# Column filters moved ahead of the split into high and low parts, with the work shared anew among Pool, Activation and Vector engines

A Trainium2 kernel in raw Bass, reviewed for correctness before it was run.

## The reference

~~~python
import numpy as np
import jax
import jax.numpy as jnp
def _softmax(x, axis=-1):
    return jax.nn.softmax(x, axis=axis)
def _gelu(x):
    return jax.nn.gelu(x, approximate=True)
def _silu(x):
    return jax.nn.silu(x)
def _sigmoid(x):
    return jax.nn.sigmoid(x)
def _layernorm(x, axis=-1, eps=1e-5):
    m = jnp.mean(x, axis=axis, keepdims=True)
    v = jnp.var(x, axis=axis, keepdims=True)
    return (x - m) / jnp.sqrt(v + eps)
def _scatter_add(tgt, idx, src, axis=0):
    return tgt.at[idx].add(src)
def _segment_sum(src, seg, n):
    return jax.ops.segment_sum(src, seg, n)
kernel_name = 'mk_conv_seq_d2_conv_nchw16_4f304d'
def setup_inputs(seed: int = 0):
    np.random.seed(seed)
    _w = jnp.asarray
    def _rec_inputs():
        import jax
        import jax.numpy as jnp
        _gk = jax.random.key(seed)
        x = 0.0002103 + 1 * jax.random.normal(jax.random.fold_in(_gk, 1), (8, 16, 512, 512), jnp.float32)
        return x
    x = _rec_inputs()
    def _L0_conv_setup():
        import jax, jax.numpy as jnp
        import numpy as np
        SOBEL_X = jnp.array([[-1.0, 0.0, 1.0], [-2.0, 0.0, 2.0], [-1.0, 0.0, 1.0]], dtype=jnp.float32) / 8.0
        SOBEL_Y = jnp.array([[-1.0, -2.0, -1.0], [0.0, 0.0, 0.0], [1.0, 2.0, 1.0]], dtype=jnp.float32) / 8.0
        TIME_STEPS = 10
        DT = 0.01
        EPS = 1e-06
        def _dwconv(u, k2d):
            C = u.shape[1]
            k = jnp.broadcast_to(k2d[None, None], (C, 1, 3, 3))
            return jax.lax.conv_general_dilated(u, k, window_strides=(1, 1), padding=((1, 1), (1, 1)), dimension_numbers=('NCHW', 'OIHW', 'NCHW'), feature_group_count=C)
        def _derivs(u):
            ux = _dwconv(u, SOBEL_X)
            uy = _dwconv(u, SOBEL_Y)
            uxx = _dwconv(ux, SOBEL_X)
            uxy = _dwconv(ux, SOBEL_Y)
            uyy = _dwconv(uy, SOBEL_Y)
            c = lambda t: jnp.clip(t, -10.0, 10.0)
            return (c(ux), c(uy), c(uxx), c(uxy), c(uyy))
        key = jax.random.key(seed)
        x = jax.random.normal(key, (8, 16, 512, 512), dtype=jnp.float32)
        return {'x': x, 'alpha_param': jnp.float32(0.1), 'beta_param': jnp.float32(0.01)}
    _L0_conv_all = _L0_conv_setup()
    _L0_conv_in = {k: v for k, v in _L0_conv_all.items() if k in ('alpha_param', 'beta_param', )}
    del _L0_conv_all
    def _L1_conv_setup():
        import jax, jax.numpy as jnp
        import numpy as np
        SOBEL_X = jnp.array([[-1.0, 0.0, 1.0], [-2.0, 0.0, 2.0], [-1.0, 0.0, 1.0]], dtype=jnp.float32) / 8.0
        SOBEL_Y = jnp.array([[-1.0, -2.0, -1.0], [0.0, 0.0, 0.0], [1.0, 2.0, 1.0]], dtype=jnp.float32) / 8.0
        TIME_STEPS = 10
        DT = 0.01
        EPS = 1e-06
        def _dwconv(u, k2d):
            C = u.shape[1]
            k = jnp.broadcast_to(k2d[None, None], (C, 1, 3, 3))
            return jax.lax.conv_general_dilated(u, k, window_strides=(1, 1), padding=((1, 1), (1, 1)), dimension_numbers=('NCHW', 'OIHW', 'NCHW'), feature_group_count=C)
        def _derivs(u):
            ux = _dwconv(u, SOBEL_X)
            uy = _dwconv(u, SOBEL_Y)
            uxx = _dwconv(ux, SOBEL_X)
            uxy = _dwconv(ux, SOBEL_Y)
            uyy = _dwconv(uy, SOBEL_Y)
            c = lambda t: jnp.clip(t, -10.0, 10.0)
            return (c(ux), c(uy), c(uxx), c(uxy), c(uyy))
        key = jax.random.key(seed)
        x = jax.random.normal(key, (8, 16, 512, 512), dtype=jnp.float32)
        return {'x': x, 'alpha_param': jnp.float32(0.1), 'beta_param': jnp.float32(0.01)}
    _L1_conv_all = _L1_conv_setup()
    _L1_conv_in = {k: v for k, v in _L1_conv_all.items() if k in ('alpha_param', 'beta_param', )}
    del _L1_conv_all
    return {
        "x": x,
        "L0_conv_alpha_param": _L0_conv_in["alpha_param"],
        "L0_conv_beta_param": _L0_conv_in["beta_param"],
        "L1_conv_alpha_param": _L1_conv_in["alpha_param"],
        "L1_conv_beta_param": _L1_conv_in["beta_param"],
    }
def reference(x, L0_conv_alpha_param, L0_conv_beta_param, L1_conv_alpha_param, L1_conv_beta_param):
    import jax
    import jax.numpy as jnp
    def _L0_conv_ref(x, alpha_param, beta_param):
        import jax, jax.numpy as jnp
        import numpy as np
        SOBEL_X = jnp.array([[-1.0, 0.0, 1.0], [-2.0, 0.0, 2.0], [-1.0, 0.0, 1.0]], dtype=jnp.float32) / 8.0
        SOBEL_Y = jnp.array([[-1.0, -2.0, -1.0], [0.0, 0.0, 0.0], [1.0, 2.0, 1.0]], dtype=jnp.float32) / 8.0
        TIME_STEPS = 10
        DT = 0.01
        EPS = 1e-06
        def _dwconv(u, k2d):
            C = u.shape[1]
            k = jnp.broadcast_to(k2d[None, None], (C, 1, 3, 3))
            return jax.lax.conv_general_dilated(u, k, window_strides=(1, 1), padding=((1, 1), (1, 1)), dimension_numbers=('NCHW', 'OIHW', 'NCHW'), feature_group_count=C)
        def _derivs(u):
            ux = _dwconv(u, SOBEL_X)
            uy = _dwconv(u, SOBEL_Y)
            uxx = _dwconv(ux, SOBEL_X)
            uxy = _dwconv(ux, SOBEL_Y)
            uyy = _dwconv(uy, SOBEL_Y)
            c = lambda t: jnp.clip(t, -10.0, 10.0)
            return (c(ux), c(uy), c(uxx), c(uxy), c(uyy))
        alpha = jnp.abs(alpha_param)
        beta = jnp.abs(beta_param)
        def step(u, _):
            ux, uy, uxx, uxy, uyy = _derivs(u)
            g2 = ux * ux + uy * uy
            denK = jnp.maximum(1.0 + g2, EPS)
            K = jnp.clip((uxx * uyy - uxy * uxy) / (denK * denK + EPS), -5.0, 5.0)
            denH = jnp.sqrt(1.0 + g2 + EPS)
            H = ((1.0 + uy * uy) * uxx - 2.0 * ux * uy * uxy + (1.0 + ux * ux) * uyy) / (2.0 * denH ** 3 + EPS)
            H = jnp.clip(H, -5.0, 5.0)
            diff = jnp.clip(alpha * K + beta * H, -1.0, 1.0)
            u = u + DT * diff
            u = jnp.pad(u[:, :, 1:-1, 1:-1], ((0, 0), (0, 0), (1, 1), (1, 1)), mode='edge')
            return (u, None)
        u, _ = jax.lax.scan(step, x, None, length=TIME_STEPS)
        return 0.7 * u + 0.3 * x
    def _L1_conv_ref(x, alpha_param, beta_param):
        import jax, jax.numpy as jnp
        import numpy as np
        SOBEL_X = jnp.array([[-1.0, 0.0, 1.0], [-2.0, 0.0, 2.0], [-1.0, 0.0, 1.0]], dtype=jnp.float32) / 8.0
        SOBEL_Y = jnp.array([[-1.0, -2.0, -1.0], [0.0, 0.0, 0.0], [1.0, 2.0, 1.0]], dtype=jnp.float32) / 8.0
        TIME_STEPS = 10
        DT = 0.01
        EPS = 1e-06
        def _dwconv(u, k2d):
            C = u.shape[1]
            k = jnp.broadcast_to(k2d[None, None], (C, 1, 3, 3))
            return jax.lax.conv_general_dilated(u, k, window_strides=(1, 1), padding=((1, 1), (1, 1)), dimension_numbers=('NCHW', 'OIHW', 'NCHW'), feature_group_count=C)
        def _derivs(u):
            ux = _dwconv(u, SOBEL_X)
            uy = _dwconv(u, SOBEL_Y)
            uxx = _dwconv(ux, SOBEL_X)
            uxy = _dwconv(ux, SOBEL_Y)
            uyy = _dwconv(uy, SOBEL_Y)
            c = lambda t: jnp.clip(t, -10.0, 10.0)
            return (c(ux), c(uy), c(uxx), c(uxy), c(uyy))
        alpha = jnp.abs(alpha_param)
        beta = jnp.abs(beta_param)
        def step(u, _):
            ux, uy, uxx, uxy, uyy = _derivs(u)
            g2 = ux * ux + uy * uy
            denK = jnp.maximum(1.0 + g2, EPS)
            K = jnp.clip((uxx * uyy - uxy * uxy) / (denK * denK + EPS), -5.0, 5.0)
            denH = jnp.sqrt(1.0 + g2 + EPS)
            H = ((1.0 + uy * uy) * uxx - 2.0 * ux * uy * uxy + (1.0 + ux * ux) * uyy) / (2.0 * denH ** 3 + EPS)
            H = jnp.clip(H, -5.0, 5.0)
            diff = jnp.clip(alpha * K + beta * H, -1.0, 1.0)
            u = u + DT * diff
            u = jnp.pad(u[:, :, 1:-1, 1:-1], ((0, 0), (0, 0), (1, 1), (1, 1)), mode='edge')
            return (u, None)
        u, _ = jax.lax.scan(step, x, None, length=TIME_STEPS)
        return 0.7 * u + 0.3 * x
    def _gn(v, G=8, eps=1e-5):
        B_, C_, H_, W_ = v.shape
        g = v.reshape(B_, G, C_ // G, H_, W_)
        m = jnp.mean(g, axis=(2, 3, 4), keepdims=True)
        s = jnp.var(g, axis=(2, 3, 4), keepdims=True)
        return ((g - m) / jnp.sqrt(s + eps)).reshape(v.shape)
    def _ln_c(v, eps=1e-6):
        m = jnp.mean(v, axis=1, keepdims=True)
        s = jnp.var(v, axis=1, keepdims=True)
        return (v - m) / jnp.sqrt(s + eps)
    def _ln_t(v, eps=1e-5):
        m = jnp.mean(v, axis=-1, keepdims=True)
        s = jnp.var(v, axis=-1, keepdims=True)
        return (v - m) / jnp.sqrt(s + eps)
    def _to_tokens(v):
        B_, C_, H_, W_ = v.shape
        return v.reshape(B_, C_, H_ * W_).transpose(0, 2, 1)
    def _from_tokens(t, like):
        B_, C_, H_, W_ = like.shape
        return t.transpose(0, 2, 1).reshape(B_, C_, H_, W_)
    x = _L0_conv_ref(x, L0_conv_alpha_param, L0_conv_beta_param)
    x = _L1_conv_ref(x, L1_conv_alpha_param, L1_conv_beta_param)
    return x
_drawn_inputs = setup_inputs
def setup_inputs(seed=0):
    import zlib
    import numpy as np
    out = dict(_drawn_inputs(seed))
    spreads = {}
    factors = {}
    for name, (base, spread) in spreads.items():
        noise = np.random.default_rng([zlib.crc32(name.encode()), seed]).standard_normal(out[name].shape)
        drawn = base * np.exp(spread * noise) if base else spread * noise
        out[name] = jnp.asarray(drawn.astype(out[name].dtype))
    for name, factor in factors.items():
        out[name] = (out[name] * factor).astype(out[name].dtype)
    return out
~~~

## The kernel before

This version passed the check below.

~~~python
from contextlib import ExitStack
import concourse.bass as bass
from concourse import mybir
ALU = mybir.AluOpType
ACT = mybir.ActivationFunctionType
F32 = mybir.dt.float32
F32R = mybir.dt.float32r
I32 = mybir.dt.int32
AX = mybir.AxisListType
P = 128
IMAGES = 8
STRIDE = 124
CLASSES = 4
TAIL_ROWS = P // IMAGES
UNIT = 3
PAD = 2
STEPS = 10
LAYERS = 2
DT = 0.01
EPS = 1e-6
LN2 = 0.6931471805599453
SAFE_MAX = 9.7
SMOOTH = {-1: 1, 0: 2, 1: 1}
SLOPE = {-1: -1, 1: 1}
SMOOTH2 = {-2: 1, -1: 4, 0: 6, 1: 4, 2: 1}
SMOOTH_SLOPE = {-2: -1, -1: -2, 1: 2, 2: 1}
SLOPE2 = {-2: 1, 0: -2, 2: 1}
FIELDS = {
    "b": (SLOPE, SMOOTH, 1 / 8),
    "r": (SLOPE2, SMOOTH2, 1 / 64),
    "a": (SMOOTH, SLOPE, 1 / 8),
    "q": (SMOOTH_SLOPE, SMOOTH_SLOPE, 1 / 64),
    "p": (SMOOTH2, SLOPE2, 1 / 64),
}
BANDS = [(f, w) for f, (_, cols, _) in FIELDS.items() for w in sorted(set(cols.values()))]
def curvature_flow(nc, x, alphas, betas, out):
    n_images, rows, cols = x.shape
    groups = n_images // IMAGES
    slots = CLASSES * IMAGES + 1
    tail = slots - 1
    units = slots // UNIT
    layer_units = units * STEPS
    width = cols + 2 * PAD
    tail_row = STRIDE * CLASSES
    assert slots % UNIT == 0 and units % 2 == 1 and layer_units % 2 == 0
    assert tail_row + TAIL_ROWS == rows and n_images % IMAGES == 0
    saved = nc.dram_tensor("layer_input", (P, slots, cols), F32).ap()
    with ExitStack() as ctx:
        def sb(name, shape, dt=F32):
            return ctx.enter_context(nc.sbuf_tensor(name, shape, dt))
        def sem(name):
            return ctx.enter_context(nc.semaphore(name))
        U = sb("state", [P, slots, width])
        HI = [sb(f"state_hi{i}", [P, UNIT, width], F32R) for i in range(2)]
        LO = [sb(f"state_lo{i}", [P, UNIT, width], F32R) for i in range(2)]
        W = sb("bands", [P, 2, len(BANDS), P], F32R)
        base = sb("bases", [P, 2, len(FIELDS), P])
        kinds = ["bs", "bb", "rs", "aa", "qq", "g", "rk"]
        work = sb("work", [P, 2 * len(kinds) * UNIT, cols])
        buf = {k: [work[:, (2 * i + h) * UNIT:(2 * i + h + 1) * UNIT, :] for h in range(2)]
               for i, k in enumerate(kinds)}
        BS, BB, RS, AA, QQ, G, RK = (buf[k] for k in kinds)
        stage = work[:, 0:slots, :]
        params = sb("params", [P, 4])
        factor = sb("factors", [P, LAYERS, 6])
        cur = sb("factors_of_layer", [P, 6])
        peak = sb("peaks", [P, CLASSES + 1])
        peak_all = sb("peaks_of_all_rows", [P, CLASSES + 1])
        peak1 = sb("peak", [P, 1])
        clip_flag = sb("clip_flag", [P, 1], I32)
        def bank(name):
            return ctx.enter_context(nc.psum_tensor(name, [P, cols], F32))
        PB, PR = [bank("ps_b")] * 2, [bank("ps_r")] * 2
        PA, PQ, PP = ([bank(f"ps_{f}{i}") for i in range(2)] for f in "aqp")
        PS = {"b": PB, "r": PR, "a": PA, "q": PQ, "p": PP}
        zeroed = sem("zeroed")
        based = sem("based")
        banded = sem("banded")
        params_in = sem("params_in")
        setup = sem("setup")
        loading = sem("loading")
        loaded = sem("loaded")
        peaked = sem("peaked")
        peak_reduced = sem("peak_reduced")
        flag_made = sem("flag_made")
        factors_set = sem("factors_set")
        staging = sem("staging")
        staged = sem("staged")
        scaled = sem("scaled")
        blended = sem("blended")
        storing = sem("storing")
        state_saved = sem("state_saved")
        hi_made = sem("hi_made")
        split_made = sem("split_made")
        ready = {f: sem(f"{f}_ready") for f in FIELDS}
        clipped = sem("clipped")
        b_read, r_read = sem("b_read"), sem("r_read")
        a_squared, q_squared = sem("a_squared"), sem("q_squared")
        a_read, q_read, p_read = sem("a_read"), sem("q_read"), sem("p_read")
        g_made = sem("g_made")
        t1_made, t2_made = sem("t1_made"), sem("t2_made")
        k_numer = sem("k_numer")
        d_squared, k_logged, k_recip = sem("d_squared"), sem("k_logged"), sem("k_recip")
        h_logged, h_powered, h_logged2, h_recip = (sem(n) for n in ("h_logged", "h_powered", "h_logged2", "h_recip"))
        h_sum1, h_numer = sem("h_sum1"), sem("h_numer")
        k_scaled, k_clipped = sem("k_scaled"), sem("k_clipped")
        h_scaled, h_clipped = sem("h_scaled"), sem("h_clipped")
        d_summed, d_clipped = sem("d_summed"), sem("d_clipped")
        added, updated = sem("added"), sem("updated")
        moving = sem("moving")
        exchanged = sem("exchanged")
        SPLIT0 = 4
        BANK1, BANK2 = 1, 2
        BUF = 2
        EXCH = units - 3
        block = ctx.enter_context(nc.Block())
        @block.sync
        def _(sp):
            for n, v in enumerate([*alphas, *betas]):
                sp.dma_start(params[:, n:n + 1], v.partition_broadcast(P)).then_inc(params_in, 16)
            sp.sem_inc(exchanged, EXCH)
            sp.sem_inc(state_saved, 1)
            sp.wait_ge(zeroed, 2)
            def exchange(m, s0):
                n = 0
                def move(dst, src):
                    nonlocal n
                    sp.dma_start(dst, src).then_inc(moving, 16)
                    n += 1
                if m < 3:
                    k = min(UNIT, IMAGES - UNIT * m)
                    move(U[0:1, s0:s0 + k, :], U[1:2, s0:s0 + k, :])
                if m == 2:
                    move(U[126:128, 0:1, :], U[2:4, IMAGES:IMAGES + 1, :])
                if m >= 3:
                    k = min(UNIT, tail - UNIT * m)
                    up = s0 - IMAGES
                    move(U[126:128, bass.ds(up, k), :], U[2:4, bass.ds(s0, k), :])
                    down = s0 - 1
                    move(U[0:2, bass.ds(down, UNIT), :], U[124:126, bass.ds(down - IMAGES, UNIT), :])
                if m == units - 1:
                    for i in range(IMAGES):
                        t0, s = TAIL_ROWS * i, tail - IMAGES + i
                        move(U[t0:t0 + 2, tail, :], U[124:126, s, :])
                        move(U[126:128, s, :], U[t0 + 2:t0 + 4, tail, :])
                    move(U[TAIL_ROWS - 1:P:TAIL_ROWS, tail, :], U[TAIL_ROWS - 2:P:TAIL_ROWS, tail, :])
                sp.wait_ge(moving, 16 * n)
                sp.sem_clear(moving)
                sp.sem_inc(exchanged, 1)
            def all_steps(layer_no):
                with sp.Fori(0, STEPS) as step:
                    first = layer_no * layer_units + step * units
                    for m in range(3):
                        sp.wait_ge(updated, first + (m + 1 + BUF))
                        exchange(m, UNIT * m)
                    with sp.Fori(3, units - 1) as m:
                        sp.wait_ge(updated, first + m + (1 + BUF))
                        exchange(3, m * UNIT)
                    sp.wait_ge(updated, first + (units + BUF))
                    exchange(units - 1, UNIT * (units - 1))
            with sp.Fori(0, groups) as g:
                im0 = g * IMAGES
                def image_rows(dst, src, own):
                    pairs = []
                    for c in range(CLASSES):
                        lo, hi = (0 if c == 0 else 2, P - 2) if own else (0, P)
                        pairs.append((dst[lo:hi, c * IMAGES:(c + 1) * IMAGES, :],
                                      src[bass.ds(im0, IMAGES), c * STRIDE + lo:c * STRIDE + hi, :].rearrange("i r c -> r i c")))
                    lo = 2 if own else 0
                    for i in range(IMAGES):
                        pairs.append((dst[TAIL_ROWS * i + lo:TAIL_ROWS * (i + 1), tail, :],
                                      src[im0 + i, tail_row + lo:rows, :]))
                    return pairs
                data = U[:, :, PAD:PAD + cols]
                pairs = image_rows(data, x, False)
                for a, b in pairs:
                    sp.dma_start(a, b).then_inc(loading, 16)
                sp.wait_ge(loading, 16 * len(pairs))
                sp.sem_clear(loading)
                sp.sem_inc(loaded, 1)
                for layer in range(LAYERS):
                    all_steps(g * LAYERS + layer)
                    pairs = image_rows(stage, x, False) if layer == 0 else [(stage, saved)]
                    for a, b in pairs:
                        sp.dma_start(a, b).then_inc(staging, 16)
                    sp.wait_ge(staging, 16 * len(pairs))
                    sp.sem_clear(staging)
                    sp.sem_inc(staged, 1)
                    sp.wait_ge(blended, (g * LAYERS + layer) * (CLASSES + 1) + (CLASSES + 2))
                    pairs = [(saved, data)] if layer == 0 else [(b, a) for a, b in image_rows(data, out, True)]
                    for a, b in pairs:
                        sp.dma_start(a, b).then_inc(storing, 16)
                    sp.wait_ge(storing, 16 * len(pairs))
                    sp.sem_clear(storing)
                    sp.sem_inc(state_saved, 1)
        @block.gpsimd
        def _(pool):
            pool.memset(U[:, :, 0:PAD], 0.0).then_inc(zeroed, 1)
            pool.memset(U[:, :, PAD + cols:width], 0.0).then_inc(zeroed, 1)
            pool.wait_ge(zeroed, 2)
            pool.sem_inc(k_numer, BUF)
            pool.sem_inc(updated, BUF)
            count = 0
            def chain(ins):
                nonlocal count
                ins.then_inc(based, 1)
                count += 1
                pool.wait_ge(based, count)
            for f, (taps, _, scale) in enumerate(FIELDS.values()):
                m = base[:, 0, f, :]
                chain(pool.memset(m, 0.0))
                for d, tap in taps.items():
                    chain(pool.affine_select(out=m, in_=m, compare_op=ALU.not_equal, fill=tap * scale, base=-d,
                                             pattern=[[-1, P]], channel_multiplier=1))
                blocks = base[:, 1, f, :].rearrange("p (b c) -> p b c", b=IMAGES)
                chain(pool.affine_select(out=blocks, in_=m.rearrange("p (b c) -> p b c", b=IMAGES),
                                         compare_op=ALU.is_ge, fill=0.0, base=0,
                                         pattern=[[-TAIL_ROWS, IMAGES], [0, TAIL_ROWS]], channel_multiplier=1))
                chain(pool.affine_select(out=blocks, in_=blocks,
                                         compare_op=ALU.is_ge, fill=0.0, base=TAIL_ROWS - 1,
                                         pattern=[[TAIL_ROWS, IMAGES], [0, TAIL_ROWS]], channel_multiplier=-1))
            def slots_of(k):
                return (k % units) * UNIT
            def split(n, h):
                s = slots_of(n)
                u = U[:, bass.ds(s, UNIT), :]
                pool.wait_ge(exchanged, n + 1)
                pool.wait_ge(ready["p"], n * UNIT + (SPLIT0 - UNIT))
                pool.tensor_copy(HI[h][:], u).then_inc(hi_made, 1)
                pool.wait_ge(hi_made, n + 1)
                pool.tensor_tensor(LO[h][:], u, HI[h][:].bitcast(F32), ALU.subtract).then_inc(split_made, 1)
            def k_numerator(n, h):
                pool.wait_ge(p_read, n * UNIT + (UNIT + BANK2))
                pool.tensor_tensor(RS[h], RS[h], QQ[h], ALU.subtract).then_inc(k_numer, 1)
            def update(n, h):
                s = slots_of(n)
                inner = U[:, bass.ds(s, UNIT), PAD + 1:PAD + cols - 1]
                pool.wait_ge(d_clipped, n + 1)
                pool.tensor_tensor(inner, inner, RK[h][:, :, 1:cols - 1], ALU.add).then_inc(added, 1)
                pool.wait_ge(added, n + 1)
                pool.tensor_copy(U[:, bass.ds(s, UNIT), PAD:PAD + cols:cols - 1],
                                 U[:, bass.ds(s, UNIT), PAD + 1:PAD + cols - 1:cols - 3]).then_inc(updated, 1)
            with pool.Fori(0, groups) as g:
                pool.wait_ge(loaded, g + 1)
                pool.wait_ge(peaked, (g + 1) * (CLASSES + 1))
                pool.partition_all_reduce(peak_all[:], peak[:], P, bass.bass_isa.ReduceOp.max).then_inc(peak_reduced, 1)
                with pool.Fori(0, LAYERS) as layer:
                    n0 = (g * LAYERS + layer) * layer_units
                    pool.wait_ge(blended, (g * LAYERS + layer) * (CLASSES + 1) + 1)
                    split(n0, 0)
                    split(n0 + 1, 1)
                    k_numerator(n0, 0)
                    split(n0 + 2, 0)
                    pool.wait_ge(state_saved, g * LAYERS + layer + 1)
                    with pool.Fori(n0 + 2, n0 + (layer_units - 2), 2) as k:
                        for h in range(2):
                            k_numerator(k + (h - 1), 1 - h)
                            update(k + (h - 2), h)
                            split(k + (h + 1), 1 - h)
                    k = n0 + layer_units
                    k_numerator(k - 3, 1)
                    update(k - 4, 0)
                    split(k - 1, 1)
                    k_numerator(k - 2, 0)
                    update(k - 3, 1)
                    k_numerator(k - 1, 1)
                    update(k - 2, 0)
                    update(k - 1, 1)
        @block.tensor
        def _(pe):
            pe.wait_ge(banded, 2)
            pe.sem_inc(ready["p"], SPLIT0)
            bank_free = {"b": b_read, "r": r_read, "a": a_read, "q": q_read, "p": p_read}
            def unit(n, h, last):
                pe.wait_ge(split_made, n + 1)
                for j in range(UNIT):
                    kind = 1 if last and j == UNIT - 1 else 0
                    t = n * UNIT + j
                    half = (h + j) % 2
                    for f, (_, taps, _) in FIELDS.items():
                        pe.wait_ge(bank_free[f], t + 1)
                        ps = PS[f][half]
                        parts = [(d, w, part[h]) for d, w in taps.items() for part in (HI, LO)]
                        for i, (d, w, part) in enumerate(parts):
                            mm = pe.matmul(ps[:], W[:, kind, BANDS.index((f, w)), :],
                                           part[:, j, PAD + d:PAD + d + cols],
                                           start=(i == 0), stop=(i == len(parts) - 1))
                        mm.then_inc(ready[f], 1)
            with pe.Fori(0, groups * LAYERS * layer_units, 2 * units) as n0:
                with pe.Fori(n0, n0 + (units - 1), 2) as n:
                    unit(n, 0, False)
                    unit(n + 1, 1, False)
                unit(n0 + (units - 1), 0, True)
                with pe.Fori(n0 + units, n0 + (2 * units - 1), 2) as n:
                    unit(n, 1, False)
                    unit(n + 1, 0, False)
                unit(n0 + (2 * units - 1), 1, True)
        @block.scalar
        def _(act):
            act.preload_act_table_set("natural_log_exp_and_others")
            act.sem_inc(b_read, BANK1)
            act.sem_inc(r_read, BANK1)
            def squares(n, h, j, clip):
                t = n * UNIT + j
                half = (h + j) % 2
                if clip:
                    act.wait_ge(clipped, t + 1)
                else:
                    act.wait_ge(ready["b"], t + 1)
                if j == 0:
                    act.wait_ge(h_scaled, n + 1)
                act.activation(BS[h][:, j, :], PS["b"][half][:], ACT.Copy)
                act.activation(BB[h][:, j, :], PS["b"][half][:], ACT.Square).then_inc(b_read, 1)
                if not clip:
                    act.wait_ge(ready["r"], t + 1)
                if j == 0:
                    act.wait_ge(d_summed, n + 1)
                act.activation(RS[h][:, j, :], PS["r"][half][:], ACT.Copy).then_inc(r_read, 1)
                if not clip:
                    act.wait_ge(ready["a"], t + 1)
                act.activation(AA[h][:, j, :], PS["a"][half][:], ACT.Square).then_inc(a_squared, 1)
                if not clip:
                    act.wait_ge(ready["q"], t + 1)
                if j == 0:
                    act.wait_ge(k_numer, n + 1)
                act.activation(QQ[h][:, j, :], PS["q"][half][:], ACT.Square).then_inc(q_squared, 1)
            def k_chain(n, h, i):
                if i == 0:
                    act.wait_ge(g_made, n * UNIT + UNIT)
                    act.wait_ge(updated, n + 1)
                    act.activation(RK[h], G[h], ACT.Square, bias=1.0).then_inc(d_squared, 1)
                if i == 1:
                    act.wait_ge(d_squared, n + 1)
                    act.activation(RK[h], RK[h], ACT.Ln, bias=EPS).then_inc(k_logged, 1)
                if i == 2:
                    act.wait_ge(k_logged, n + 1)
                    act.activation(RK[h], RK[h], ACT.Exp, scale=-1.0).then_inc(k_recip, 1)
            def h_chain(n, h, i):
                if i == 0:
                    act.wait_ge(d_squared, n + 1)
                    act.activation(G[h], G[h], ACT.Ln, bias=1.0 + EPS).then_inc(h_logged, 1)
                if i == 1:
                    act.wait_ge(h_logged, n + 1)
                    act.activation(G[h], G[h], ACT.Exp, scale=1.5, bias=LN2).then_inc(h_powered, 1)
                if i == 2:
                    act.wait_ge(h_powered, n + 1)
                    act.activation(G[h], G[h], ACT.Ln, bias=EPS).then_inc(h_logged2, 1)
                if i == 3:
                    act.wait_ge(h_logged2, n + 1)
                    act.activation(G[h], G[h], ACT.Exp, scale=-1.0).then_inc(h_recip, 1)
            def unit(n, h, clip):
                squares(n, h, 0, clip)
                k_chain(n - 1, 1 - h, 0)
                k_chain(n - 1, 1 - h, 1)
                h_chain(n - 1, 1 - h, 0)
                squares(n, h, 1, clip)
                k_chain(n - 1, 1 - h, 2)
                h_chain(n - 1, 1 - h, 1)
                h_chain(n - 1, 1 - h, 2)
                squares(n, h, 2, clip)
                h_chain(n - 1, 1 - h, 3)
            def layer_steps(n0, clip):
                for j in range(UNIT):
                    squares(n0, 0, j, clip)
                with act.Fori(n0 + 1, n0 + (layer_units - 1), 2) as n:
                    unit(n, 1, clip)
                    unit(n + 1, 0, clip)
                unit(n0 + (layer_units - 1), 1, clip)
                for i in range(3):
                    k_chain(n0 + (layer_units - 1), 1, i)
                for i in range(4):
                    h_chain(n0 + (layer_units - 1), 1, i)
            with act.Fori(0, groups) as g:
                act.wait_ge(flag_made, g + 1)
                clips = act.value_load(clip_flag[0:1, 0:1], min_val=0, max_val=1)
                with act.Fori(0, LAYERS) as layer:
                    n0 = (g * LAYERS + layer) * layer_units
                    with act.If(clips == 0):
                        layer_steps(n0, False)
                    with act.Else():
                        layer_steps(n0, True)
                    act.wait_ge(staged, g * LAYERS + layer + 1)
                    for c in range(CLASSES + 1):
                        part = stage[:, c * IMAGES:min((c + 1) * IMAGES, slots), :]
                        act.activation(part, part, ACT.Copy, scale=0.3).then_inc(scaled, 1)
        @block.vector
        def _(dve):
            for s, v in ((a_read, BANK2), (q_read, BANK2), (p_read, BANK2), (h_scaled, BUF), (d_summed, BUF)):
                dve.sem_inc(s, v)
            dve.wait_ge(based, sum(len(t[0]) + 3 for t in FIELDS.values()))
            for kind in range(2):
                for i, (f, w) in enumerate(BANDS):
                    last = dve.tensor_scalar(W[:, kind, i, :], base[:, kind, list(FIELDS).index(f), :], float(w), None, ALU.mult)
                last.then_inc(banded, 1)
            dve.wait_ge(params_in, 16 * 2 * LAYERS)
            dve.scalar_tensor_tensor(out=peak[:, 0:4], in0=params[:], scalar=-1.0, in1=params[:],
                                     op0=ALU.mult, op1=ALU.max).then_inc(setup, 1)
            dve.wait_ge(setup, 1)
            for layer in range(LAYERS):
                for i in range(2):
                    for j, v in enumerate((DT, 5 * DT, -5 * DT)):
                        last = dve.tensor_scalar(factor[:, layer, 3 * i + j:3 * i + j + 1],
                                                 peak[:, i * LAYERS + layer:i * LAYERS + layer + 1], v, None, ALU.mult)
            last.then_inc(setup, 1)
            dve.wait_ge(setup, 2)
            dve.sem_inc(blended, 1)
            def products(n, h, j, clip):
                t = n * UNIT + j
                half = (h + j) % 2
                if clip:
                    for f in FIELDS:
                        dve.wait_ge(ready[f], t + (1 + SPLIT0 if f == "p" else 1))
                        last = dve.tensor_scalar(PS[f][half][:], PS[f][half][:], 10.0, -10.0, ALU.min, ALU.max)
                    last.then_inc(clipped, 1)
                bs, bb, rs, aa, gg = (x[h][:, j, :] for x in (BS, BB, RS, AA, G))
                dve.wait_ge(a_squared, t + 1)
                dve.tensor_tensor(bs, PS["a"][half][:], bs, ALU.mult).then_inc(a_read, 1)
                dve.tensor_tensor(gg, aa, bb, ALU.add).then_inc(g_made, 1)
                dve.wait_ge(q_squared, t + 1)
                dve.wait_ge(a_read, t + (1 + BANK2))
                dve.scalar_tensor_tensor(out=bs, in0=bs, scalar=-2.0, in1=PS["q"][half][:],
                                         op0=ALU.mult, op1=ALU.mult).then_inc(q_read, 1)
                dve.scalar_tensor_tensor(out=aa, in0=aa, scalar=1.0, in1=rs, op0=ALU.add, op1=ALU.mult).then_inc(t2_made, 1)
                dve.wait_ge(ready["p"], t + (1 + SPLIT0))
                dve.scalar_tensor_tensor(out=bb, in0=bb, scalar=1.0, in1=PS["p"][half][:],
                                         op0=ALU.add, op1=ALU.mult).then_inc(t1_made, 1)
                dve.tensor_tensor(rs, PS["p"][half][:], rs, ALU.mult).then_inc(p_read, 1)
            def finish(n, h, i):
                if i == 0:
                    dve.wait_ge(t2_made, n * UNIT + UNIT)
                    dve.wait_ge(t1_made, n * UNIT + UNIT)
                    dve.tensor_tensor(BB[h], BB[h], AA[h], ALU.add).then_inc(h_sum1, 1)
                if i == 1:
                    dve.wait_ge(k_numer, n + (1 + BUF))
                    dve.wait_ge(k_recip, n + 1)
                    dve.scalar_tensor_tensor(out=RS[h], in0=RS[h], scalar=cur[:, 0:1], in1=RK[h],
                                             op0=ALU.mult, op1=ALU.mult).then_inc(k_scaled, 1)
                    dve.wait_ge(h_sum1, n + 1)
                    dve.tensor_tensor(BB[h], BB[h], BS[h], ALU.add).then_inc(h_numer, 1)
                    dve.wait_ge(k_scaled, n + 1)
                    dve.tensor_scalar(RS[h], RS[h], cur[:, 1:2], cur[:, 2:3], ALU.min, ALU.max).then_inc(k_clipped, 1)
                if i == 2:
                    dve.wait_ge(h_numer, n + 1)
                    dve.wait_ge(h_recip, n + 1)
                    dve.scalar_tensor_tensor(out=RK[h], in0=BB[h], scalar=cur[:, 3:4], in1=G[h],
                                             op0=ALU.mult, op1=ALU.mult).then_inc(h_scaled, 1)
                    dve.wait_ge(h_scaled, n + (1 + BUF))
                    dve.tensor_scalar(RK[h], RK[h], cur[:, 4:5], cur[:, 5:6], ALU.min, ALU.max).then_inc(h_clipped, 1)
                    dve.wait_ge(h_clipped, n + 1)
                    dve.wait_ge(k_clipped, n + 1)
                    dve.tensor_tensor(RK[h], RK[h], RS[h], ALU.add).then_inc(d_summed, 1)
                    dve.wait_ge(d_summed, n + (1 + BUF))
                    dve.tensor_scalar(RK[h], RK[h], DT, -DT, ALU.min, ALU.max).then_inc(d_clipped, 1)
            def unit(n, h, clip):
                for j in range(UNIT):
                    products(n, h, j, clip)
                    finish(n - 1, 1 - h, j)
            def layer_steps(n0, clip):
                for j in range(UNIT):
                    products(n0, 0, j, clip)
                with dve.Fori(n0 + 1, n0 + (layer_units - 1), 2) as n:
                    unit(n, 1, clip)
                    unit(n + 1, 0, clip)
                unit(n0 + (layer_units - 1), 1, clip)
                for i in range(3):
                    finish(n0 + (layer_units - 1), 1, i)
                if not clip:
                    dve.sem_inc(clipped, layer_units * UNIT)
            with dve.Fori(0, groups) as g:
                dve.wait_ge(loaded, g + 1)
                for c in range(CLASSES + 1):
                    dve.tensor_reduce(peak[:, c:c + 1], U[:, c * IMAGES:min((c + 1) * IMAGES, slots), :], AX.XY, ALU.max,
                                      apply_absolute_value=True).then_inc(peaked, 1)
                dve.wait_ge(peak_reduced, g + 1)
                dve.tensor_reduce(peak1[:], peak_all[:], AX.X, ALU.max).then_inc(setup, 1)
                dve.wait_ge(setup, g + 3)
                dve.tensor_scalar(clip_flag[:], peak1[:], SAFE_MAX, None, ALU.is_gt).then_inc(flag_made, 1)
                dve.wait_ge(flag_made, g + 1)
                clips = dve.value_load(clip_flag[0:1, 0:1], min_val=0, max_val=1)
                with dve.Fori(0, LAYERS) as layer:
                    n0 = (g * LAYERS + layer) * layer_units
                    dve.tensor_copy(cur[:], factor[:, layer, :]).then_inc(factors_set, 1)
                    dve.wait_ge(factors_set, g * LAYERS + layer + 1)
                    with dve.If(clips == 0):
                        layer_steps(n0, False)
                    with dve.Else():
                        layer_steps(n0, True)
                    for c in range(CLASSES + 1):
                        s0, s1 = c * IMAGES, min((c + 1) * IMAGES, slots)
                        part = U[:, s0:s1, PAD:PAD + cols]
                        dve.wait_ge(scaled, (g * LAYERS + layer) * (CLASSES + 1) + (c + 1))
                        dve.scalar_tensor_tensor(out=part, in0=part, scalar=0.7, in1=stage[:, s0:s1, :],
                                                 op0=ALU.mult, op1=ALU.add).then_inc(blended, 1)
def kernel(x, L0_conv_alpha_param, L0_conv_beta_param, L1_conv_alpha_param, L1_conv_beta_param):
    import numpy as _np
    import concourse.bacc as _bacc
    from concourse import mybir as _mybir
    from concourse.bass_utils import run_bass_kernel_spmd as _run
    nc = _bacc.Bacc("TRN2", target_bir_lowering=False, num_devices=1)
    x = _np.ascontiguousarray(x)
    images = x.reshape((-1,) + x.shape[2:])
    arrays = {"x": images}
    for name, v in (("alpha0", L0_conv_alpha_param), ("alpha1", L1_conv_alpha_param),
                    ("beta0", L0_conv_beta_param), ("beta1", L1_conv_beta_param)):
        arrays[name] = _np.ascontiguousarray(v).reshape(1)
    f32 = _mybir.dt.float32
    aps = {n: nc.dram_tensor(n, a.shape, f32, kind="ExternalInput").ap() for n, a in arrays.items()}
    out = nc.dram_tensor("out", images.shape, f32, kind="ExternalOutput").ap()
    curvature_flow(nc, aps["x"], [aps["alpha0"], aps["alpha1"]], [aps["beta0"], aps["beta1"]], out)
    r = _run(nc, [arrays], core_ids=[0])
    return r.results[0]["out"].reshape(x.shape)
~~~

## The change

The change cuts TensorE work by factoring the column filters. GpSimd first forms a smoothed row `v` (1, 2, 1) and a difference row `d` (-1, 0, 1) for each slot, and the matmuls then need only one-, two- or three-tap column filters on top, so a slot takes 18 matmuls instead of 34. ScalarE now makes the float32r high parts and GpSimd the low parts, pipelined slot by slot rather than unit by unit. The K numerator subtraction moves from GpSimd to VectorE to make room.

~~~diff
--- before.py
+++ after.py
@@ -19,21 +19,22 @@
 DT = 0.01
 EPS = 1e-6
 LN2 = 0.6931471805599453
 SAFE_MAX = 9.7
+ONE = {0: 1}
 SMOOTH = {-1: 1, 0: 2, 1: 1}
 SLOPE = {-1: -1, 1: 1}
 SMOOTH2 = {-2: 1, -1: 4, 0: 6, 1: 4, 2: 1}
 SMOOTH_SLOPE = {-2: -1, -1: -2, 1: 2, 2: 1}
 SLOPE2 = {-2: 1, 0: -2, 2: 1}
 FIELDS = {
-    "b": (SLOPE, SMOOTH, 1 / 8),
-    "r": (SLOPE2, SMOOTH2, 1 / 64),
-    "a": (SMOOTH, SLOPE, 1 / 8),
-    "q": (SMOOTH_SLOPE, SMOOTH_SLOPE, 1 / 64),
-    "p": (SMOOTH2, SLOPE2, 1 / 64),
+    "b": (SLOPE, "v", ONE, 1 / 8),
+    "r": (SLOPE2, "v", SMOOTH, 1 / 64),
+    "a": (SMOOTH, "d", ONE, 1 / 8),
+    "q": (SMOOTH_SLOPE, "v", SLOPE, 1 / 64),
+    "p": (SMOOTH2, "d", SLOPE, 1 / 64),
 }
-BANDS = [(f, w) for f, (_, cols, _) in FIELDS.items() for w in sorted(set(cols.values()))]
+BANDS = [(f, w) for f, (_, _, cols, _) in FIELDS.items() for w in sorted(set(cols.values()))]
 def curvature_flow(nc, x, alphas, betas, out):
     n_images, rows, cols = x.shape
     groups = n_images // IMAGES
     slots = CLASSES * IMAGES + 1
@@ -50,10 +51,13 @@
             return ctx.enter_context(nc.sbuf_tensor(name, shape, dt))
         def sem(name):
             return ctx.enter_context(nc.semaphore(name))
         U = sb("state", [P, slots, width])
-        HI = [sb(f"state_hi{i}", [P, UNIT, width], F32R) for i in range(2)]
-        LO = [sb(f"state_lo{i}", [P, UNIT, width], F32R) for i in range(2)]
+        wide = cols + 2
+        pair_sums = [sb(f"pair_sums{i}", [P, wide + 1]) for i in range(2)]
+        VD = {x: [sb(f"{x}{i}", [P, wide]) for i in range(2)] for x in "vd"}
+        HI = {x: sb(f"{x}_hi", [P, UNIT, wide], F32R) for x in "vd"}
+        LO = {x: sb(f"{x}_lo", [P, UNIT, wide], F32R) for x in "vd"}
         W = sb("bands", [P, 2, len(BANDS), P], F32R)
         base = sb("bases", [P, 2, len(FIELDS), P])
         kinds = ["bs", "bb", "rs", "aa", "qq", "g", "rk"]
         work = sb("work", [P, 2 * len(kinds) * UNIT, cols])
@@ -89,10 +93,12 @@
         scaled = sem("scaled")
         blended = sem("blended")
         storing = sem("storing")
         state_saved = sem("state_saved")
+        pair_made = sem("pair_made")
+        vd_made = sem("vd_made")
         hi_made = sem("hi_made")
-        split_made = sem("split_made")
+        lo_made = sem("lo_made")
         ready = {f: sem(f"{f}_ready") for f in FIELDS}
         clipped = sem("clipped")
         b_read, r_read = sem("b_read"), sem("r_read")
         a_squared, q_squared = sem("a_squared"), sem("q_squared")
@@ -108,9 +114,10 @@
         d_summed, d_clipped = sem("d_summed"), sem("d_clipped")
         added, updated = sem("added"), sem("updated")
         moving = sem("moving")
         exchanged = sem("exchanged")
-        SPLIT0 = 4
+        SPLIT0 = 3
+        LOW0 = 4
         BANK1, BANK2 = 1, 2
         BUF = 2
         EXCH = units - 3
         block = ctx.enter_context(nc.Block())
@@ -197,17 +204,17 @@
         def _(pool):
             pool.memset(U[:, :, 0:PAD], 0.0).then_inc(zeroed, 1)
             pool.memset(U[:, :, PAD + cols:width], 0.0).then_inc(zeroed, 1)
             pool.wait_ge(zeroed, 2)
-            pool.sem_inc(k_numer, BUF)
             pool.sem_inc(updated, BUF)
+            pool.sem_inc(lo_made, LOW0)
             count = 0
             def chain(ins):
                 nonlocal count
                 ins.then_inc(based, 1)
                 count += 1
                 pool.wait_ge(based, count)
-            for f, (taps, _, scale) in enumerate(FIELDS.values()):
+            for f, (taps, _, _, scale) in enumerate(FIELDS.values()):
                 m = base[:, 0, f, :]
                 chain(pool.memset(m, 0.0))
                 for d, tap in taps.items():
                     chain(pool.affine_select(out=m, in_=m, compare_op=ALU.not_equal, fill=tap * scale, base=-d,
@@ -220,19 +227,37 @@
                                          compare_op=ALU.is_ge, fill=0.0, base=TAIL_ROWS - 1,
                                          pattern=[[TAIL_ROWS, IMAGES], [0, TAIL_ROWS]], channel_multiplier=-1))
             def slots_of(k):
                 return (k % units) * UNIT
-            def split(n, h):
-                s = slots_of(n)
-                u = U[:, bass.ds(s, UNIT), :]
-                pool.wait_ge(exchanged, n + 1)
-                pool.wait_ge(ready["p"], n * UNIT + (SPLIT0 - UNIT))
-                pool.tensor_copy(HI[h][:], u).then_inc(hi_made, 1)
-                pool.wait_ge(hi_made, n + 1)
-                pool.tensor_tensor(LO[h][:], u, HI[h][:].bitcast(F32), ALU.subtract).then_inc(split_made, 1)
-            def k_numerator(n, h):
-                pool.wait_ge(p_read, n * UNIT + (UNIT + BANK2))
-                pool.tensor_tensor(RS[h], RS[h], QQ[h], ALU.subtract).then_inc(k_numer, 1)
+            def filter_columns(n, h, j):
+                t = n * UNIT + j
+                s = slots_of(n) + j
+                if j == 0:
+                    pool.wait_ge(exchanged, n + 1)
+                def u(start, count):
+                    return U[:, bass.ds(s, 1), start:start + count].rearrange("p a c -> p (a c)")
+                v, d, pair = VD["v"][(h + j) % 2], VD["d"][(h + j) % 2], pair_sums[(h + j) % 2]
+                pool.tensor_tensor(pair[:], u(0, wide + 1), u(1, wide + 1), ALU.add).then_inc(pair_made, 1)
+                pool.wait_ge(lo_made, t * 2 + (2 + LOW0 - 4))
+                pool.tensor_tensor(d[:], u(2, wide), u(0, wide), ALU.subtract).then_inc(vd_made, 1)
+                pool.wait_ge(pair_made, t + 1)
+                pool.tensor_tensor(v[:], pair[:, 0:wide], pair[:, 1:wide + 1], ALU.add).then_inc(vd_made, 1)
+            def low_parts(n, h, j):
+                pool.wait_ge(hi_made, n * UNIT + (j + 1))
+                for x in "vd":
+                    pool.tensor_tensor(LO[x][:, j, :], VD[x][(h + j) % 2][:], HI[x][:, j, :].bitcast(F32),
+                                       ALU.subtract).then_inc(lo_made, 1)
+            def unit(k, h, with_update, last=False):
+                filter_columns(k, h, 2)
+                low_parts(k, h, 1)
+                if not last:
+                    filter_columns(k + 1, 1 - h, 0)
+                low_parts(k, h, 2)
+                if with_update:
+                    update(k - 2, h)
+                if not last:
+                    filter_columns(k + 1, 1 - h, 1)
+                    low_parts(k + 1, 1 - h, 0)
             def update(n, h):
                 s = slots_of(n)
                 inner = U[:, bass.ds(s, UNIT), PAD + 1:PAD + cols - 1]
                 pool.wait_ge(d_clipped, n + 1)
@@ -246,45 +271,39 @@
                 pool.partition_all_reduce(peak_all[:], peak[:], P, bass.bass_isa.ReduceOp.max).then_inc(peak_reduced, 1)
                 with pool.Fori(0, LAYERS) as layer:
                     n0 = (g * LAYERS + layer) * layer_units
                     pool.wait_ge(blended, (g * LAYERS + layer) * (CLASSES + 1) + 1)
-                    split(n0, 0)
-                    split(n0 + 1, 1)
-                    k_numerator(n0, 0)
-                    split(n0 + 2, 0)
+                    filter_columns(n0, 0, 0)
+                    filter_columns(n0, 0, 1)
+                    low_parts(n0, 0, 0)
+                    unit(n0, 0, False)
+                    unit(n0 + 1, 1, False)
                     pool.wait_ge(state_saved, g * LAYERS + layer + 1)
                     with pool.Fori(n0 + 2, n0 + (layer_units - 2), 2) as k:
-                        for h in range(2):
-                            k_numerator(k + (h - 1), 1 - h)
-                            update(k + (h - 2), h)
-                            split(k + (h + 1), 1 - h)
-                    k = n0 + layer_units
-                    k_numerator(k - 3, 1)
-                    update(k - 4, 0)
-                    split(k - 1, 1)
-                    k_numerator(k - 2, 0)
-                    update(k - 3, 1)
-                    k_numerator(k - 1, 1)
-                    update(k - 2, 0)
-                    update(k - 1, 1)
+                        unit(k, 0, True)
+                        unit(k + 1, 1, True)
+                    unit(n0 + (layer_units - 2), 0, True)
+                    unit(n0 + (layer_units - 1), 1, True, last=True)
+                    update(n0 + (layer_units - 2), 0)
+                    update(n0 + (layer_units - 1), 1)
         @block.tensor
         def _(pe):
             pe.wait_ge(banded, 2)
             pe.sem_inc(ready["p"], SPLIT0)
             bank_free = {"b": b_read, "r": r_read, "a": a_read, "q": q_read, "p": p_read}
             def unit(n, h, last):
-                pe.wait_ge(split_made, n + 1)
                 for j in range(UNIT):
                     kind = 1 if last and j == UNIT - 1 else 0
                     t = n * UNIT + j
+                    pe.wait_ge(lo_made, t * 2 + (2 + LOW0))
                     half = (h + j) % 2
-                    for f, (_, taps, _) in FIELDS.items():
+                    for f, (_, x, taps, _) in FIELDS.items():
                         pe.wait_ge(bank_free[f], t + 1)
                         ps = PS[f][half]
-                        parts = [(d, w, part[h]) for d, w in taps.items() for part in (HI, LO)]
+                        parts = [(d, w, part[x]) for d, w in taps.items() for part in (HI, LO)]
                         for i, (d, w, part) in enumerate(parts):
                             mm = pe.matmul(ps[:], W[:, kind, BANDS.index((f, w)), :],
-                                           part[:, j, PAD + d:PAD + d + cols],
+                                           part[:, j, 1 + d:1 + d + cols],
                                            start=(i == 0), stop=(i == len(parts) - 1))
                         mm.then_inc(ready[f], 1)
             with pe.Fori(0, groups * LAYERS * layer_units, 2 * units) as n0:
                 with pe.Fori(n0, n0 + (units - 1), 2) as n:
@@ -323,8 +342,13 @@
                     act.wait_ge(ready["q"], t + 1)
                 if j == 0:
                     act.wait_ge(k_numer, n + 1)
                 act.activation(QQ[h][:, j, :], PS["q"][half][:], ACT.Square).then_inc(q_squared, 1)
+            def high_parts(t, h, j):
+                act.wait_ge(vd_made, t * 2 + 2)
+                act.wait_ge(ready["p"], t + (SPLIT0 - UNIT + 1))
+                act.activation(HI["v"][:, j, :], VD["v"][(h + j) % 2][:], ACT.Copy)
+                act.activation(HI["d"][:, j, :], VD["d"][(h + j) % 2][:], ACT.Copy).then_inc(hi_made, 1)
             def k_chain(n, h, i):
                 if i == 0:
                     act.wait_ge(g_made, n * UNIT + UNIT)
                     act.wait_ge(updated, n + 1)
@@ -347,26 +371,35 @@
                     act.activation(G[h], G[h], ACT.Ln, bias=EPS).then_inc(h_logged2, 1)
                 if i == 3:
                     act.wait_ge(h_logged2, n + 1)
                     act.activation(G[h], G[h], ACT.Exp, scale=-1.0).then_inc(h_recip, 1)
-            def unit(n, h, clip):
-                squares(n, h, 0, clip)
+            def slot(n, h, j, clip, last=False):
+                squares(n, h, j, clip)
+                t = n * UNIT + (j + 2)
+                if j == 0:
+                    high_parts(t, h, 2)
+                elif not last:
+                    high_parts(t, 1 - h, j - 1)
+            def unit(n, h, clip, last=False):
+                slot(n, h, 0, clip, last)
                 k_chain(n - 1, 1 - h, 0)
                 k_chain(n - 1, 1 - h, 1)
                 h_chain(n - 1, 1 - h, 0)
-                squares(n, h, 1, clip)
+                slot(n, h, 1, clip, last)
                 k_chain(n - 1, 1 - h, 2)
                 h_chain(n - 1, 1 - h, 1)
                 h_chain(n - 1, 1 - h, 2)
-                squares(n, h, 2, clip)
+                slot(n, h, 2, clip, last)
                 h_chain(n - 1, 1 - h, 3)
             def layer_steps(n0, clip):
+                high_parts(n0 * UNIT, 0, 0)
+                high_parts(n0 * UNIT + 1, 0, 1)
                 for j in range(UNIT):
-                    squares(n0, 0, j, clip)
+                    slot(n0, 0, j, clip)
                 with act.Fori(n0 + 1, n0 + (layer_units - 1), 2) as n:
                     unit(n, 1, clip)
                     unit(n + 1, 0, clip)
-                unit(n0 + (layer_units - 1), 1, clip)
+                unit(n0 + (layer_units - 1), 1, clip, last=True)
                 for i in range(3):
                     k_chain(n0 + (layer_units - 1), 1, i)
                 for i in range(4):
                     h_chain(n0 + (layer_units - 1), 1, i)
@@ -384,9 +417,9 @@
                         part = stage[:, c * IMAGES:min((c + 1) * IMAGES, slots), :]
                         act.activation(part, part, ACT.Copy, scale=0.3).then_inc(scaled, 1)
         @block.vector
         def _(dve):
-            for s, v in ((a_read, BANK2), (q_read, BANK2), (p_read, BANK2), (h_scaled, BUF), (d_summed, BUF)):
+            for s, v in ((a_read, BANK2), (q_read, BANK2), (p_read, BANK2), (h_scaled, BUF), (d_summed, BUF), (k_numer, BUF)):
                 dve.sem_inc(s, v)
             dve.wait_ge(based, sum(len(t[0]) + 3 for t in FIELDS.values()))
             for kind in range(2):
                 for i, (f, w) in enumerate(BANDS):
@@ -429,8 +462,10 @@
                 if i == 0:
                     dve.wait_ge(t2_made, n * UNIT + UNIT)
                     dve.wait_ge(t1_made, n * UNIT + UNIT)
                     dve.tensor_tensor(BB[h], BB[h], AA[h], ALU.add).then_inc(h_sum1, 1)
+                    dve.wait_ge(p_read, n * UNIT + (UNIT + BANK2))
+                    dve.tensor_tensor(RS[h], RS[h], QQ[h], ALU.subtract).then_inc(k_numer, 1)
                 if i == 1:
                     dve.wait_ge(k_numer, n + (1 + BUF))
                     dve.wait_ge(k_recip, n + 1)
                     dve.scalar_tensor_tensor(out=RS[h], in0=RS[h], scalar=cur[:, 0:1], in1=RK[h],
~~~

## The check

The check is the build for the chip, then a run in the instruction-level simulator with its race detector on. The run must end, and the outputs must be finite and agree with the reference within bounds. The ways it can end:

A. it passes
B. a data race: two accesses to the same memory (SBUF, PSUM or DRAM) that nothing orders, a PSUM bank conflict among them
C. a semaphore race: a wait that different increments can meet, or an increment or clear that is not ordered with a wait and can change what the wait sees
D. deadlock or hang: instructions wait on each other for ever, whether the build finds the cycle, the simulator stops, or the run times out
E. NaN or inf turns up in an output or on the way
F. wrong values: finite, but they differ from the reference by more than the check allows
G. a read of memory that was never written or still holds another tile's data, or an access out of bounds
H. the build refuses the kernel: no space, an operand or instruction that the hardware rules do not allow, or a check of the builder such as low-precision accumulation
I. the chip stops the program with an error

## The review, before the run

**Algebra.** `v[c]` and `d[c]` are centred on padded column `c+1`, and the matmul reads `1 + d:1 + d + cols`, so tap 0 lands on image column 0. SMOOTH on `v` gives 1,4,6,4,1. SLOPE on `v` gives -1,-2,0,2,1. SLOPE on `d` gives 1,0,-2,0,1. These are the old five-tap filters over the same zero padding. Reads of U end at 1+515 = 516 = `width`.

**VD and pair_sums (two deep).** The index `(h+j)%2` is the parity of t = 3n+j, because `layer_units` is even.
- `lo_made` starts at 4 and gains 2 per slot. The wait `t * 2 + (2 + LOW0 - 4)` = 2t+2 therefore needs `low_parts` of t-2, the last reader of that VD pair.
- The pair write precedes that wait. Pool program order still puts `low_parts(t-2)` before it, and that call waited on `hi_made`, which follows `vd_made` of t-2. So the old pair read is finished.
- The read of pair by `v` has its own wait on `pair_made`, t+1.

**HI and LO (three deep by j).** `ready["p"]` starts at 3, so ACT's wait for t+1 means PE has finished slot t-3, `p` being the last field. LO is covered through `hi_made`. PE waits for `t * 2 + (2 + LOW0)`, which is both low parts of t, and through Pool's wait also both high parts. Pool's read of HI at t-3 is ordered before ACT's overwrite through PE.

**Counts.** `vd_made` and `lo_made` gain two per slot, from Pool alone. `hi_made` gains one, from ACT alone. `k_numer`, seed included, now comes only from DVE. The `SPLIT0` change is matched in both DVE waits on `ready["p"]`. The largest count is 4 + 2·10560 = 21124.

**Trip coverage.** Pool runs filter 0, 1, low 0, filter 2, low 1, filter 3 and so on. `last=True` omits only the next unit's calls. Updates run over 0..107 in units, then 108 and 109. ACT issues high 0 and 1, then high t+2 after squares t, stopping at the layer's last slot.

**Deadlock.** A tight loop is ACT's `high_parts(3k+4)` in unit k. It needs Pool's `filter_columns(k+1, 1)`, which sits after `update(k-2)`. That needs `d_clipped` of k-2, hence `h_recip` of k-2, which ACT issued in unit k-1. `k_chain(n-1, 0)` needs update n-3, in Pool's unit n-1, whose `low_parts` need only earlier high parts. `filter_columns(n, 0)` needs exchange n-8, and update n-4 is already behind it. No cycle.

**U against the exchange.** While unit m is filtered, the exchanges still possible belong to units m-7..m-3 of this step or m+4..10 of the previous one. The former write units up to m-3 and the latter start at slot 3m+4. Unit m is untouched. Waiting only at j == 0 suffices.

**K numerator on DVE.** The `p_read` wait closes the RS hazard. `q_squared` was awaited in `products`. ACT's rewrite of QQ still waits on `k_numer`.

**Layer ends.** `stage` overlaps `work` but none of the new buffers. Pool's `blended` wait gates the next filters. The `state_saved` wait still precedes the first update.

**Space.** About 204.5 KB per partition plus small tensors, against roughly 213 KB usable after the DMA scratch (the Trainium skill, "SBUF — State Buffer"). PSUM is still eight banks.

**Numerics.** The split still carries high and low parts, and the Pool sums round in fp32. The updates are small, so neither matters.

**Least trust.** `U[:, bass.ds(s, 1), start:start + count].rearrange("p a c -> p (a c)")` merges a one-long dimension of step 516 with a run of 514 or 515. A builder that tests strides without skipping size 1 would refuse it. Next come ScalarE writing float32r, and the extra register expressions on Pool and ACT. The addresses themselves stay within slots 0..32.

Chances: A 0.78, B 0.05, C 0.02, D 0.04, E 0.01, F 0.03, G 0.01, H 0.05, I 0.01.

Forecast: A.

## The result

The version passed the check.

## An earlier try

An earlier version of this change failed with a data race:

~~~text
RaceCondition: Single-core race (core 0)
WRITE(pair_sums) without proper synchronization with prior op READ(pair_sums) which is Pool instruction #45, but this WRITE is only synchronized with Pool instructions through #43.
Prior Instruction I-631 :  PL TensorTensor wait:S[pair_made]>=R[Pool_tmp_628] out=[dt.float32@v0_set:[[514, 128], [1, 514]]] in=[dt.float32@pair_sums_set:[[515, 128], [1, 514]], dt.float32@pair_sums_set+1:[[515, 128], [1, 514]]] op=AluOpType.add  update:S[vd_made]++1
Current Instruction I-632 :  PL TensorTensor out=[dt.float32@pair_sums_set:[[515, 128], [1, 515]]] in=[dt.float32@state_set+516:[[17028, 128], [1, 515]], dt.float32@state_set+517:[[17028, 128], [1, 515]]] op=AluOpType.add  update:S[pair_made]++1
~~~

From that version to this one:

~~~diff
--- before.py
+++ after.py
@@ -53,7 +53,7 @@
             return ctx.enter_context(nc.semaphore(name))
         U = sb("state", [P, slots, width])
         wide = cols + 2
-        pair = sb("pair_sums", [P, wide + 1])
+        pair_sums = [sb(f"pair_sums{i}", [P, wide + 1]) for i in range(2)]
         VD = {x: [sb(f"{x}{i}", [P, wide]) for i in range(2)] for x in "vd"}
         HI = {x: sb(f"{x}_hi", [P, UNIT, wide], F32R) for x in "vd"}
         LO = {x: sb(f"{x}_lo", [P, UNIT, wide], F32R) for x in "vd"}
@@ -116,6 +116,7 @@
         moving = sem("moving")
         exchanged = sem("exchanged")
         SPLIT0 = 3
+        LOW0 = 4
         BANK1, BANK2 = 1, 2
         BUF = 2
         EXCH = units - 3
@@ -205,6 +206,7 @@
             pool.memset(U[:, :, PAD + cols:width], 0.0).then_inc(zeroed, 1)
             pool.wait_ge(zeroed, 2)
             pool.sem_inc(updated, BUF)
+            pool.sem_inc(lo_made, LOW0)
             count = 0
             def chain(ins):
                 nonlocal count
@@ -233,8 +235,9 @@
                     pool.wait_ge(exchanged, n + 1)
                 def u(start, count):
                     return U[:, bass.ds(s, 1), start:start + count].rearrange("p a c -> p (a c)")
-                v, d = VD["v"][(h + j) % 2], VD["d"][(h + j) % 2]
+                v, d, pair = VD["v"][(h + j) % 2], VD["d"][(h + j) % 2], pair_sums[(h + j) % 2]
                 pool.tensor_tensor(pair[:], u(0, wide + 1), u(1, wide + 1), ALU.add).then_inc(pair_made, 1)
+                pool.wait_ge(lo_made, t * 2 + (2 + LOW0 - 4))
                 pool.tensor_tensor(d[:], u(2, wide), u(0, wide), ALU.subtract).then_inc(vd_made, 1)
                 pool.wait_ge(pair_made, t + 1)
                 pool.tensor_tensor(v[:], pair[:, 0:wide], pair[:, 1:wide + 1], ALU.add).then_inc(vd_made, 1)
@@ -291,7 +294,7 @@
                 for j in range(UNIT):
                     kind = 1 if last and j == UNIT - 1 else 0
                     t = n * UNIT + j
-                    pe.wait_ge(lo_made, t * 2 + 2)
+                    pe.wait_ge(lo_made, t * 2 + (2 + LOW0))
                     half = (h + j) % 2
                     for f, (_, x, taps, _) in FIELDS.items():
                         pe.wait_ge(bank_free[f], t + 1)
~~~

## Why

**What decides it.** The version passed build, race detector and comparison. An earlier try with one `pair` buffer, no `lo_made` seed and no `lo_made` wait in `filter_columns` failed with a race on `pair_sums`.

**pair_sums.** In the report, I-631 is the `v` sum reading `pair_sums`, and I-632 is the next pair sum writing it. Both are Pool instructions. The writer was "only synchronized with Pool instructions through #43" and the reader was #45, so queue order on one engine does not count as completion here. The read at `state_set+516`, one slot of width 516 further on, and the adjacent numbers fit the prologue: `filter_columns(n0, 0, 0)` followed directly by `filter_columns(n0, 0, 1)`.

With two buffers, pair(t) overwrites what v(t-2) read, and a chain orders them:
- v(t-2) raises `vd_made`;
- ACT's `act.wait_ge(vd_made, t * 2 + 2)` precedes the high parts of t-2, which raise `hi_made`;
- Pool's `low_parts` of t-2 waits on `hi_made` and stands before `filter_columns` of t.

Pool's order from the layer start is filter 0, filter 1, low 0, filter 2, low 1, filter 3, so low(t-2) comes first wherever t is at least 2. As the code reads, the doubled pair then needs no wait of its own.

**VD.** Ahead of filter(t) in Pool's queue stands low(t-2), which reads the VD buffers that filter(t) overwrites. `pool.wait_ge(lo_made, t * 2 + (2 + LOW0 - 4))` asks for 2t+2. The seed of 4 plus two for each of slots 0..t-2 gives 4 + 2(t-1) = 2t+2, exactly both low parts of t-2. At t = 0 and 1 it asks for 2 and 4, which the seed meets. Without this wait, the `d` write of most slots would follow the last low-part read on the same engine with only the pair sum, and no wait for that read, between, the same kind of hazard as the reported one (not run).

**The seed.** `lo_made` starts at 4, so PE's wait moved to `t * 2 + (2 + LOW0)`. Left at 2t+2, it could release PE two slots early, before HI and LO of t exist (not run).

**HI and LO.** They are indexed by j alone, three deep. `ready["p"]` starts at 3, so `t + (SPLIT0 - UNIT + 1)` = t+1 means PE has finished slot t-3. `p` is the last field of a slot. LO inherits this through `hi_made`. Keeping `SPLIT0` at 4 with the same formula would still ask for slot t-3, since seed and wait move together; a change on one side alone would break it (not run).

**K numerator.** The subtraction is now in DVE's `finish`, behind `dve.wait_ge(p_read, n * UNIT + (UNIT + BANK2))`. The `k_numer` seed moved to DVE with it, so the semaphore has one incrementing engine. ACT still waits on `k_numer` before rewriting QQ.

**Numbers.** SMOOTH over `v` gives 1, 4, 6, 4, 1; SLOPE over `v` gives -1, -2, 0, 2, 1; SLOPE over `d` gives 1, 0, -2, 0, 1. The column index moved from `PAD + d` to `1 + d` because `v` and `d` are centred one padded column later.

**Not settled.** The second buffer and the `lo_made` wait arrived together. No run shown has the second buffer without the wait, and the failing report gives a race on `pair_sums` alone. The check also says nothing about speed.

## On a chip

The code gives HI and LO the dtype F32R and lets ScalarE and GpSimd write them; how the chip rounds there, and so how exact the high and low split is, rests on nothing shown. VectorE instructions with two SBUF inputs and GpSimd instructions that read SBUF can block each other over the shared read interface (the Trainium skill, "SBUF — State Buffer"), so the gain in time is open as well.

## The review in hindsight

The forecast was right. The step closest to a known failure is the second bullet on VD and `pair_sums`. It noticed that "The pair write precedes that wait", so the new `lo_made` wait of the same slot does not protect that write, and it then found the chain from `vd_made` through `hi_made` to `low_parts` of t-2. The earlier try failed at that buffer, when it was one deep. The count 2t+2 for the VD buffers also holds.

A pass does not test the ranking of risks. The least trust went to the `rearrange` of a one-long dimension, which the builder accepted. The earlier try failed where Pool reused its own scratch from one slot to the next; the review gave a data race 0.05, the same as a refusal by the build. The deadlock and exchange arguments agree with the pass.

## What to carry to other kernels

When an engine with hand-written semaphores writes scratch that it read itself one step earlier, look for a wait or chain that proves the read complete; the race report above shows that this check does not count queue order on the Pool engine as completion. When buffers are doubled, name the reader two steps back and trace the chain from its increment to the new write. When a semaphore gains a seed, recompute every wait on it with numbers for the first two or three steps.
